# A change to a kernel

A Trainium2 kernel in raw Bass. Each change is traced through the code before it is run; then its result is given, and at the end why.

## The inputs

From the reference program:

~~~python
kernel_name = 'mk_flamingo_gated_d2_seqx_r8_7bd7d8'
~~~

The reference program's inputs, by name, type and shape:

~~~text
x: float32 [4, 256, 256]
ctx_2048: float32 [4, 256, 256]
g_xattn: float32 [2]
g_ffn: float32 [2]
L0_ffn_gate_w: float32 [256, 8]
L0_ffn_w1: float32 [8, 256, 128]
L0_ffn_b1: float32 [8, 128]
L0_ffn_w2: float32 [8, 128, 256]
L0_ffn_b2: float32 [8, 256]
L0_ffn_shared_w1: float32 [256, 256]
L0_ffn_shared_b1: float32 [256]
L0_ffn_shared_w2: float32 [256, 256]
L0_ffn_shared_b2: float32 [256]
L1_ffn_rw1: float32 [256, 128]
L1_ffn_rw2: float32 [128, 8]
L1_ffn_w1: float32 [8, 256, 1024]
L1_ffn_b1: float32 [8, 1024]
L1_ffn_w2: float32 [8, 1024, 256]
L1_ffn_b2: float32 [8, 256]
~~~

## The kernel

This version passes the check below. Parts that the changes do not touch are left out, as marked.

~~~python
from contextlib import ExitStack
import numpy as np
import concourse.bass as bass
from concourse import mybir
F32 = mybir.dt.float32
BF16 = mybir.dt.bfloat16
F16 = mybir.dt.float16
I32 = mybir.dt.int32
U32 = mybir.dt.uint32
ALU = mybir.AluOpType
ACT = mybir.ActivationFunctionType
AX = mybir.AxisListType
P = 128
# ... lines 14 to 17 left out
X_SCALE = 256.0
W_SCALE = 64.0
G_SCALE = 16.0
# ... lines 21 to 26 left out
    def __init__(self, sem, step=1):
        self.sem, self.step, self.n = sem, step, 0
# ... lines 29 to 32 left out
def flamingo(nc, x, ctx, ctx_t, gates2, gate_w, w1a, b1a, w2a, b2a, rw1, rw2, w1d, b1d, w2d, b2d, out):
    N, D = x.shape
    T = N // P
    KC = D // P
    E = gate_w.shape[2]
    B = 4
    S = N // B
    HT = T // 2
    CA = w1a.shape[1]
    with ExitStack() as stack:
        def sb(name, shape, dt):
            return stack.enter_context(nc.sbuf_tensor(name, shape, dt))
        def sem(name):
            return stack.enter_context(nc.semaphore(name))
        HEADS = 16
        DH = D // HEADS
        ROWS = len(Q_PART) * DH
        HID = w1d.shape[3]
        HC8 = HID // P
        PAIRS = 2 * N
        TILES = PAIRS // P + E - 1
# ... lines 54 to 58 left out
        k_parts = nc.dram_tensor("k_parts", [3, D, N], BF16).ap()
        W1_ = sb("W1", [P, 64 * 256], F32)
        arena = sb("arena", [P, 113 * 256], F32)
        def at(kb, shape, dt):
            size = 1
            for n in shape:
                size *= n
            words = size * mybir.dt.size(dt) // 4
            o = int(kb * 256)
            v = arena[:, o:o + words].bitcast(dt) if dt != F32 else arena[:, o:o + words]
            if len(shape) == 1:
                return v
            names = "abcd"[:len(shape)]
            return v.rearrange(f"p ({' '.join(names)}) -> p {' '.join(names)}",
                               **{c: n for c, n in zip(names, shape)})
        X = sb("X", [P, T, D], F32)
# ... lines 75 to 77 left out
        iota_e = sb("iota_e", [P, E], F32)
        g_raw = sb("g_raw", [P, 4], F32)
        tg = sb("tg", [P, 4], F32)
# ... lines 81 to 87 left out
        KS = W1_[:, 48 * 256:60 * 256].bitcast(BF16).rearrange("p (s k n) -> p s k n", s=3, k=KC)
        KR = W1_[:, 40 * 256:48 * 256].rearrange("p (k n) -> p k n", k=KC)
        CN = W1_[:, 32 * 256:40 * 256].rearrange("p (t d) -> p t d", t=T)
# ... lines 91 to 94 left out
        KST = [[K0[:, 0:HH], K0[:, HH:HEADS]], [K1[:, 0:HH], K1[:, HH:HEADS]], [K2[:, 0:HH], K2[:, HH:HEADS]],
# ... lines 96 to 102 left out
        VA = at(89, [T, HEADS, DH + 1], F32)
        SUFV = at(99, [T, D], F32)
        neg_mask = sb("neg_mask", [P, P], BF16)
        after = sb("after", [P, P], F32)
        ones = sb("ones", [P, P], F32)
# ... lines 108 to 116 left out
        WM = sb("WM", [P, 2, 2, HEADS], F32)
# ... lines 118 to 120 left out
        NUM = at(88, [D], F32)
        W1 = W1_[:, :].bitcast(F16).rearrange("p (e s k n) -> p e s k n", e=E, s=2, k=KC)
# ... lines 123 to 129 stand in the diff
        RHL = at(92, [2, N], F16)
        GROUPS, LANE = 4, 32
        GB16 = at(96, [HC8, E, LANE], F16)
# ... lines 133 to 135 left out
        XR = at(106, [2, ROW], U32)
# ... lines 137 to 140 left out
        XRG = XR.rearrange("p q w -> p (q w)").bitcast(F32).rearrange("p (q w) -> p q w", q=2)[:, :, D:ROW]
        XT = at(108.25, [2, KC, 2, P], F16)
# ... lines 143 to 158 stand in the diff
        WS = sb("WS", [P, 2], F32)
        GD = at(64, [2, HID], F32)
        GDL = at(88, [2, 2, HID], F16)
        RW1R = at(97.5, [KC, P], F32)
        RW1 = at(111, [2, KC, P], F16)
        RW2R = sb("RW2R", [P, E], F32)
        RW2 = sb("RW2", [P, 2, E], F16)
        B1D = sb("B1D", [P, E, HC8], F32)
        GB = sb("GB", [P, E, HC8], F32)
        GBH = sb("GBH", [P, E, HC8], F16)
        GBL = sb("GBL", [P, E, HC8], F16)
        before_b = sb("before_b", [P, P], BF16)
        ones_b = sb("ones_b", [P, P], BF16)
# ... lines 172 to 176 left out
        DTOP = sb("DTOP", [P, T, 8], F32)
        DTOPI = sb("DTOPI", [P, T, 8], U32)
        DTOPF = sb("DTOPF", [P, T, 2], F32)
# ... lines 180 to 192 stand in the diff
        CF = sb("CF", [P, T, 2, E], F32)
        WKD = sb("WKD", [P, 2, T], F32)
        CT = W1_[:, 24 * 256:32 * 256].rearrange("p (k n) -> p k n", k=KC)
# ... lines 196 to 199 left out
        VC = W1_[:, 12 * 256:16 * 256].rearrange("p (k n) -> p k n", k=KC)
# ... lines 201 to 206 left out
        GH = at(28, [CA, N], F32)
# ... lines 208 to 226 left out
        topi = DTOPI
        topf = DTOPF
        mask0 = CF[:, :, 0]
        mask1 = CF[:, :, 1]
# ... lines 231 to 236 left out
        gates3_t = at(97.5, [N // 2], BF16)[0:3 * (E + 1)]
        select = sb("select", [3 * (E + 1), E + 1], BF16)
# ... lines 239 to 244 stand in the diff
        s_ct = [sem(f"ctx_t_landed{i}") for i in range(2)]
        s_g = sem("layer_gates_landed")
# ... lines 247 to 315 left out
        s_pt = sem("exponentials_ready")
        s_pv = sem("values_product")
# ... lines 318 to 320 left out
        s_hv = sem("hidden_share_ready")
        s_obank = sem("o_banks_cleared")
# ... lines 323 to 328 stand in the diff
        s_wlo = sem("weights_low")
        s_wlate = sem("late_weights_low")
        s_dconst = sem("d_constants_made")
        s_rw = sem("router_weights_split")
        s_rwh = sem("router_weights_high")
        s_dhs = sem("d_ln_scaled")
        s_dhhi = sem("d_ln_high")
        s_dhl = sem("d_ln_split")
        s_dt_ps = sem("d_ln_transposed")
        s_dht = sem("d_ln_t_in_sbuf")
        s_r = sem("router_hidden_product")
        s_rg = sem("router_gelu")
        s_rhl = sem("router_hidden_split")
        s_dlg = sem("router_logits")
        s_dl = sem("router_logits_less_max")
        s_ex = sem("router_exponentials")
        s_m = sem("choice_masks")
        s_rank = sem("ranks_counted")
        s_ne01 = sem("choices_counted")
        s_warm = sem("exponential_table_loaded")
        s_gbz = sem("gelu_spread_cleared")
        s_slot = sem("slots_ready")
        s_eid = sem("tile_experts_ready")
        s_onehot = sem("slot_one_hots_ready")
# ... lines 353 to 362 left out
        s_gb = sem("gelu_of_b1")
        s_gb16 = sem("gelu_of_b1_spread")
# ... lines 365 to 385 left out
        ROUTED = [sum(c < E for _, c in UNITS[:n + 1]) for n in range(2 * CA)]
        UP_BANK = [n % 4 if n < CA else 2 + (n - CA) % 3 for n in range(2 * CA)]
        PRODUCT_BANK = (4, 5, 6, 7, 7, 5, 6, 4)
        DOWN_BANK = (2, 3, 5, 1, 3, 2, 4, 4)
        BLOCKS = 4 * E
        ORDER = ([("w1", e) for e in (0, 1, 2, 4, 5, 6)] + [("w2", e) for e in range(E // 2, E)]
# ... lines 392 to 399 stand in the diff
                return w1d[:, e, half], W1[:, e, 0, half], W1[:, e, 1, half]
            cs = slice(half * HC8 // 2, (half + 1) * HC8 // 2)
# ... lines 402 to 404 left out
        def _(sp):
# ... lines 406 to 409 left out
            for h in range(2):
                sp.dma_start(X[:, h * HT:(h + 1) * HT, :],
# ... lines 412 to 426 left out
            def load_k_stack(b):
                for r, s in enumerate(K_PART):
                    rows = slice(r * DH, (r + 1) * DH)
                    src = k_parts[s, :, b * S:(b + 1) * S].rearrange("(h d) n -> d h n", d=DH)
                    if b < B - 1:
                        sp.dma_start((K0, K1, K2)[b][rows], src).then_inc(s_kst[b], 16)
# ... lines 433 to 499 left out
        def _(pool):
# ... lines 501 to 564 left out
            def weights_low(i):
                _, hi, lo = weight_block(i)
                pool.wait_ge(s_whi, i + 1)
                for c in range(HID // D):
                    src = STG[:, i % 4, c * D:(c + 1) * D]
                    h, l = ((a[:, c * D:(c + 1) * D] if len(hi.shape) == 2 else a[:, c]) for a in (hi, lo))
                    ins = nc.gpsimd.tensor_tensor(l, src, h, ALU.subtract)
                ins.then_inc(s_wlo, 1)
# ... lines 573 to 592 left out
            nc.gpsimd.iota(iota_slot[:, :], [[P, TILES]], base=0, channel_multiplier=0,
                           allow_small_or_imprecise_dtypes=True).then_inc(s_dconst, 1)
            nc.gpsimd.iota(token1[:, :], [[P, T]], base=1, channel_multiplier=1,
                           allow_small_or_imprecise_dtypes=True).then_inc(s_dconst, 1)
            nc.gpsimd.iota(spare1[:, :], [[1, 1]], base=N + 1, channel_multiplier=1,
                           allow_small_or_imprecise_dtypes=True).then_inc(s_dconst, 1)
# ... lines 599 to 602 left out
            pool.wait_ge(s_dconst, 7)
# ... lines 604 to 617 left out
            weights_low(12)
            hidden_share(0)
            for i in C_BLOCKS[1]:
                weights_low(i)
            hidden_share(1)
            weights_low(C_BLOCKS[2][0])
            estimate_rstd(8, 0, 2)
            for i in C_BLOCKS[2][1:]:
# ... lines 626 to 642 stand in the diff
                    pool.wait_ge(s_xt_ps, j - 1)
                    pool.wait_ge(s_ws, j - 1)
# ... lines 645 to 647 left out
            def add_to_out(j):
# ... lines 649 to 655 left out
                pool.indirect_dma_start(out[:, :], bass.IndirectOffsetOnAxis(ap=SI[:, j:j + 1], axis=0),
                                        YS[:, j % 2], None, compute_op=ALU.add).then_inc(s_sc, 16)
# ... lines 658 to 665 left out
            pool.wait_ge(s_sc, 16 * TILES)
        @block.scalar
        def _(act):
# ... lines 669 to 674 left out
            nc.scalar.activation(tg[:, :], g_raw[:, :], ACT.Tanh).then_inc(s_tg, 1)
            def scale_ctx(h):
# ... lines 677 to 680 left out
                for k in range(KC):
                    for i in range(HT):
                        ins = nc.scalar.activation(VC[:, k, i * P:(i + 1) * P],
                                                   CT[:, k, (h * HT + i) * P:(h * HT + i + 1) * P], ACT.Copy,
                                                   scale=rw[:, h, k, i:i + 1])
                ins.then_inc(s_vc, 1)
            def scale_x(h):
                act.wait_ge(s_rx, h + 1)
                for i in range(HT):
                    for k in range(KC):
                        x = XC[:, i, k * P:(k + 1) * P]
                        ins = nc.scalar.activation(x, x, ACT.Copy, scale=rx[:, h * HT + i, k:k + 1])
                ins.then_inc(s_v, 1)
            def store_xq_t(h, src):
# ... lines 695 to 697 left out
                nc.scalar.activation(XQT.rearrange("p k n -> p (k n)"), src[:, :].bitcast(BF16),
# ... lines 699 to 706 left out
            nc.scalar.activation(GWA[:, 0].rearrange("p k e -> p (k e)"), GWR.rearrange("p k e -> p (k e)"), ACT.Copy,
                                 scale=W_SCALE).then_inc(s_act, 1)
# ... lines 709 to 714 stand in the diff
                    act.wait_ge(s_da, T)
                if i == 6:
                    act.wait_ge(s_va, 2)
                    act.wait_ge(s_suf_ps, T // 2)
                if i == 8:
                    act.wait_ge(s_kparts, 1)
                if i == 10:
                    act.wait_ge(s_kparts_out, 16 * KC)
                if i == 12:
                    act.wait_ge(s_down, T)
                if i == 20:
                    act.wait_ge(s_p2, 12)
                if i == 22:
                    act.wait_ge(s_qt_ps, 4 * B)
                if i == 24:
                    act.wait_ge(s_p2, 12 * B)
# ... lines 731 to 737 stand in the diff
            def weights_high(i):
                _, hi, _ = weight_block(i)
                act.wait_ge(s_wscaled, i + 1)
                src = STG[:, i % 4] if len(hi.shape) == 2 else STG[:, i % 4].rearrange("p (c d) -> p c d", d=D)
                nc.scalar.activation(hi, src, ACT.Copy).then_inc(s_whi, 1)
            def weights_split(i):
                weights_scale(i)
                weights_high(i)
# ... lines 746 to 758 left out
            def tanh_gap(h):
                act.wait_ge(s_z12, h + 1)
                nc.scalar.activation(th[:, h * HT:(h + 1) * HT], z12[:, h * HT:(h + 1) * HT], ACT.Tanh,
                                     scale=0.5 / (X_SCALE * W_SCALE)).then_inc(s_th, 1)
            def store_gates_t(h, src):
                act.wait_ge(s_gt_ps, h + 1)
                nc.scalar.activation(gates_t[:, h * 512:(h + 1) * 512], src[0:E + 1, :], ACT.Copy).then_inc(s_gt, 1)
            def hidden_gelu(n):
                h, c = UNITS[n]
                act.wait_ge(s_up, n + 1)
                if c >= E:
                    dst = GH[:, c, h * 512:(h + 1) * 512]
                else:
                    if ROUTED[n] > 2:
                        act.wait_ge(s_gg, ROUTED[n] - 2)
                    dst = G32[:, ROUTED[n] % 2]
                nc.scalar.activation(dst, bank[UP_BANK[n]][:, :], ACT.Gelu, bias=B1A[:, c:c + 1],
                                     scale=1.0 / (X_SCALE * W_SCALE)).then_inc(s_gelu, 1)
# ... lines 777 to 822 left out
            def hidden_weight(b):
# ... lines 824 to 826 left out
                nc.scalar.activation(WM[:, b % 2].rearrange("p i h -> p (i h)"),
                                     WZ[:, b % 2].rearrange("p i h -> p (i h)"), ACT.Exp,
                                     scale=0.25).then_inc(s_wm, 1)
            def exponentials(b, u):
                n = 12 * b + u
                act.wait_ge(s_p2, n + 1)
                if n >= 6:
                    act.wait_ge(s_pv, (n - 6) // 3 + 1)
                nc.scalar.activation(PT[:, n % 6], s2_bank[n % 2][:, :], ACT.Exp, scale=0.25).then_inc(s_pt, 1)
            def store_o(b, j):
                act.wait_ge(s_pv, 4 * b + 2 * j + 2)
# ... lines 838 to 840 left out
            def row_high(t):
                act.wait_ge(s_dhs, t + 1)
                nc.scalar.activation(DHL[:, t, 0], DHS[t], ACT.Copy).then_inc(s_dhhi, 1)
            def rows_t_out(j):
                act.wait_ge(s_dt_ps, j + 1)
                nc.scalar.activation(
                    DHT[:, :, :, j * 2 * P:(j + 1) * 2 * P].rearrange("p k s (t n) -> p t (k s) n", t=2),
                    bank[j % 2][:, :].bitcast(F16).rearrange("p (t a n) -> p t a n", t=2, n=P),
                    ACT.Copy).then_inc(s_dht, 1)
# ... lines 850 to 863 left out
            weights_scale(4)
# ... lines 865 to 876 stand in the diff
                for u in range(12):
                    if b + 1 < B:
                        for j in {0: (0, 1), 1: (2,), 2: (3,)}.get(u, ()):
                            store_q(b + 1, j)
                    if u == 8 and b + 1 < B:
                        store_minus_max(b + 1)
# ... lines 883 to 898 stand in the diff
                    if u in scale_at:
                        weights_scale(scale_at[u])
                    if u - 1 in scale_at:
                        weights_high(scale_at[u - 1])
# ... lines 903 to 932 stand in the diff
                act.wait_ge(s_xr[q], 16 * m + 16)
# ... lines 934 to 937 left out
                for hb in range(2):
                    for c in range(4 * hb, 4 * hb + 4):
# ... lines 940 to 942 left out
                        ins = nc.scalar.activation(x, x, ACT.Gelu, bias=B1D[:, e, c:c + 1],
                                                   scale=1.0 / (X_SCALE * W_SCALE))
                    ins.then_inc(s_dg, 1)
                for hb in range(2):
# ... lines 947 to 949 left out
                    nc.scalar.activation(GDL[:, q, 0, hb * 512:(hb + 1) * 512], GD[:, q, hb * 512:(hb + 1) * 512],
                                         ACT.Copy, scale=G_SCALE).then_inc(s_dgh, 1)
            def low_out(j, q, first=False):
# ... lines 953 to 956 left out
                nc.scalar.activation(YS[:, q], bank[6 + q][:, D:2 * D], ACT.Copy,
                                     scale=WS[:, q:q + 1]).then_inc(s_ysa, 1)
            act.wait_ge(s_eid, 1)
# ... lines 960 to 972 left out
        def _(pe):
            passes = ((0, 0), (0, 1), (1, 0))
# ... lines 975 to 1223 left out
            def transpose_rows(j):
                if j >= 2:
                    pe.wait_ge(s_dht, j - 1)
                v = bank[j % 2][:, :].bitcast(F16).rearrange("p (t k s n) -> p t k s n", t=2, k=KC, s=2)
                for i in range(2):
                    pe.wait_ge(s_dhl, 2 * j + i + 1)
                    for k in range(KC):
                        for s in range(2):
                            mm = nc.tensor.transpose(v[:, i, k, s], DHL[:, 2 * j + i, s, k * P:(k + 1) * P],
                                                     ident_h[:, :])
                mm.then_inc(s_dt_ps, 1)
# ... lines 1235 to 1264 left out
            for b in range(B):
                for u in range(12):
                    if 0 < b < B - 1 and u == 0:
                        transpose_q(b + 1, 2)
                    if b + 1 < B and u == 2:
# ... lines 1270 to 1274 left out
                    if b + 1 < B:
                        for m in SFM[u]:
# ... lines 1277 to 1284 stand in the diff
                    if b == 0 and u in (1, 4):
                        down(7, u // 4)
                if b + 2 < B:
                    transpose_q(b + 2, 0)
                    transpose_q(b + 2, 1)
# ... lines 1290 to 1313 stand in the diff
                nc.tensor.matmul(bank[5][:, 0:E], ones_b[:, :], MSB[:, t], start=t == 0, stop=t == T - 1)
            rank = bank[4][:, 0:T * E]
            nc.tensor.matmul(rank, before_b[:, :], MSB[:, :, :].rearrange("p t e -> p (t e)"),
                             start=True, stop=False, skip_group_check=True)
            for t in range(T - 1):
                mm = nc.tensor.matmul(rank[:, (t + 1) * E:].rearrange("p (t e) -> p t e", e=E), ones_b[:, :],
                                      MSB[:, t:t + 1].broadcast_to([P, T - 1 - t, E]), start=False,
                                      stop=t == T - 2, skip_group_check=True)
            mm.then_inc(s_rank, 1)
            pe.wait_ge(s_m, 2)
            for t in range(T):
                mm = nc.tensor.matmul(bank[3][:, 0:2 * E], ones_b[:, :],
# ... lines 1326 to 1333 stand in the diff
            def idle_outputs(n):
                if n:
                    pe.wait_ge(s_gb16, 2)
# ... lines 1337 to 1339 left out
                if True:
                    for c in range(HC8):
                        for s in range(2):
                            for g in range(GROUPS):
                                e = E // GROUPS * g + n
                                mm = nc.tensor.matmul(bank[7][LANE * g:LANE * (g + 1), 0:D], GB16[:, c, e], W2[:, e, c, s],
                                                 start=(n == 1 and c == 0 and s == 0),
                                                 stop=(n == 0 and c == HC8 - 1 and s == 1),
                                                 skip_group_check=True)
# ... lines 1349 to 1448 left out
        def _(dve):
            done = Count(s_dve)
            def step(instruction):
                dve.wait_ge(s_dve, done.on(instruction))
            def mark(instruction):
                return done.on(instruction)
            def here():
                dve.wait_ge(s_dve, done.n)
            v = nc.vector
            def ln_variance(h, n, size=HT):
                ts = slice(h * size, (h + 1) * size)
                for t in range(h * size, (h + 1) * size):
                    mark(v.bn_stats(stats[:, t], X[:, t]))
                here()
                for t in range(h * size, (h + 1) * size):
                    mark(v.bn_aggr(mv[:, t], stats[:, t]))
                here()
                v.tensor_scalar(ve[:, ts], mv[:, ts, 1], EPS, None, ALU.add).then_inc(s_ve, 1)
# ... lines 1467 to 1689 left out
            def maximum(b, u):
# ... lines 1691 to 1695 left out
                v.tensor_reduce(MX[:, b % 2, i, h0:h0 + nh], s1_bank[n % 2][:, :].rearrange("p (h n) -> p h n", h=nh),
                                AX.X, ALU.max).then_inc(s_mx, 1)
            def minus_maximum(b):
# ... lines 1699 to 1710 left out
                v.tensor_tensor(NMP[:, :, 2], NMR2[:, :, :], NMP[:, :, 1], ALU.subtract).then_inc(s_nmp, 1)
            def attention_out(b, i):
                t = 2 * b + i
                dve.wait_ge(s_wm, b + 1)
                step(v.tensor_scalar(DENR[:, :], WM[:, b % 2, i], hidden_n[:, i:i + 1], None, ALU.mult))
                dve.wait_ge(s_o_ps, t + 1)
                o = ot_bank[:, :].rearrange("p (h c) -> p h c", c=32)
                step(v.tensor_tensor(DEN[:, :], o[:, :, DH], DENR[:, :], ALU.add))
                step(v.reciprocal(DENR[:, :], DEN[:, :]))
                dve.wait_ge(s_hv, t + 1)
                num = NUM[:, :].rearrange("p (h d) -> p h d", h=HEADS)
                v.tensor_tensor(num, o[:, :, 0:DH], HV[:, i].rearrange("p (h d) -> p h d", h=HEADS),
                                ALU.add).then_inc(s_o_used, 1)
                dve.wait_ge(s_o_used, t + 1)
                step(v.tensor_tensor(num, num, DENR[:, :].unsqueeze(2).broadcast_to([P, HEADS, DH]), ALU.mult))
                step(v.scalar_tensor_tensor(out=X[:, t], in0=NUM[:, :], scalar=tg[:, 1:2], in1=X[:, t],
# ... lines 1727 to 1732 stand in the diff
            def row_low(t):
                dve.wait_ge(s_dhhi, t + 1)
                v.tensor_tensor(DHL[:, t, 1], DHS[t], DHL[:, t, 0], ALU.subtract).then_inc(s_dhl, 1)
# ... lines 1736 to 1766 left out
                maximum(0, u)
            minus_maximum(0)
# ... lines 1769 to 1774 stand in the diff
                else:
                    add_down(6)
# ... lines 1777 to 1779 left out
                if b:
                    attention_out(b - 1, 1)
                if b == 0:
                    add_down(7)
                    dve.wait_ge(s_down_used, T)
                    ln_variance(3, 7, 2)
                if b + 2 < B:
                    ln_rstd(b + 2, b + 6, 1.0, 2)
                    attention_q(b + 2)
                else:
# ... lines 1790 to 1795 stand in the diff
                                   in0=RW1R.rearrange("p k h -> p (k h)"), scalar=W_SCALE,
                                   in1=RW1[:, 0].rearrange("p k h -> p (k h)"),
# ... lines 1798 to 1840 stand in the diff
            mark(v.tensor_tensor(DTOPF[:, :, 1], PR[:, :, E], DTOPF[:, :, 0], ALU.mult))
            step(v.tensor_scalar(RS[:, :], DTOPF[:, :, 0], tg[:, 3:4], 1.0 / (G_SCALE * W_SCALE), ALU.mult, ALU.mult))
# ... lines 1843 to 1893 stand in the diff
            here()
            for i in D_BLOCKS[-2:]:
                _, hi, lo = weight_block(i)
                dve.wait_ge(s_whi, i + 1)
                v.tensor_tensor(lo, STG[:, i % 4].rearrange("p (c d) -> p c d", d=D), hi,
                                ALU.subtract).then_inc(s_wlate, 1)
# ... lines 1900 to 1906 left out
            def idle_outputs_out():
                dve.wait_ge(s_cg, 1)
                v.tensor_scalar(BX[:, :], bank[7][:, 0:D], 1.0 / (G_SCALE * W_SCALE), None,
                                ALU.mult).then_inc(s_cg_sb, 1)
                dve.wait_ge(s_cf_ps, 1)
                for h in range(2):
# ... lines 1913 to 1919 stand in the diff
                    dve.wait_ge(s_base, t // 2 + 1)
                    v.scalar_tensor_tensor(out=X[:, t], in0=bank[7 if t % 4 < 2 else 1][:, t % 2 * D:(t % 2 + 1) * D],
                                           scalar=tg[:, 3:4], in1=X[:, t], op0=ALU.mult,
                                           op1=ALU.add).then_inc(s_base_used, 1)
            def add_halves(j, q, first=False):
# ... lines 1925 to 1927 left out
                for hb in range(UP_BANKS):
# ... lines 1929 to 1931 left out
                    v.tensor_reduce(half, o, AX.X, ALU.add).then_inc(s_dadd, 1)
            def split_hidden(j, q, hb):
                dve.wait_ge(s_dgh, 2 * j + hb + 1)
                hi, lo = (GDL[:, q, s, hb * 512:(hb + 1) * 512] for s in range(2))
                v.scalar_tensor_tensor(out=lo, in0=GD[:, q, hb * 512:(hb + 1) * 512], scalar=G_SCALE, in1=hi,
                                       op0=ALU.mult, op1=ALU.subtract).then_inc(s_dgl, 1)
            def tile_out(j, q):
                dve.wait_ge(s_ysa, j + 1)
                v.scalar_tensor_tensor(out=YS[:, q], in0=bank[6 + q][:, 0:D], scalar=WS[:, q:q + 1], in1=YS[:, q],
                                       op0=ALU.mult, op1=ALU.add).then_inc(s_ys, 1)
# ... lines 1942 to 1999 left out
    shape = inputs["x"].shape
# ... lines 2001 to 2012 left out
~~~

## The check

Each version is built for the chip and then run in the instruction-level simulator with its race detector on. The run must end, and the outputs must be finite and agree with the reference within bounds. A version can fail by a data race, a semaphore race, a deadlock, NaN or inf, wrong values, a read of memory that it has not written, or a refusal by the build. The simulator fills memory that was never written with NaN and refuses most reads of bytes that still belong to an earlier tile. The race detector takes semaphore waits and drains, with what follows from them, as order. Queue order serves between TensorE's matmuls and transposes, except in the row-tile case below; on another engine it does not order a compute instruction's write after an earlier compute instruction's read, whatever the distance. It also counts as data races, when nothing orders them, two engines on one PSUM bank and 32-partition quadrant, reads included; two matmuls from different row tiles of one tiling mode into one bank and quadrant; and two Pool instructions in which different Q7 cores both read or both write the same 16 partitions, the cores being counted from each operand's start partition. A wait on an engine's compute instruction covers its earlier compute instructions. Most reads of SBUF or PSUM bytes last written under another tensor's name are refused, padding included.

## Change 1, to the kernel above

~~~diff
--- before.py
+++ after.py
@@ -123,7 +123,6 @@
         W2 = at(0, [E, HC8, 2, D], F16)
         STG = sb("STG", [P, 4, HID], F32)
         DHS0, DHS1 = at(84, [HT, D], F32), at(76, [HT, D], F32)
-        DHS = [DHS0[:, t] for t in range(HT)] + [DHS1[:, t] for t in range(HT)]
         DHL = at(68, [T, 2, D], F16)
         DHT = at(0, [KC, 2, N], F16)
         R32 = at(88, [N], F32)
@@ -143,16 +142,12 @@
         YS = at(110.25, [2, D], F32)
         AOH = at(88, [2 * T, P], F16)
         BOH = at(92, [2 * T, TILES], F16)
-        EOF_ = at(94.5, [TILES, E], F32)
         SIZ = at(95.375, [TILES], F32)
         iota_p = sb("iota_p", [P, P], F16)
         iota_slot = sb("iota_slot", [P, TILES], F32)
         token1 = sb("token1", [P, T], F32)
         spare1 = sb("spare1", [P, 1], F32)
         fold = sb("fold", [P, 2 * E], F32)
-        SMOD = sb("SMOD", [P, T, 2], U32)
-        SMODF = sb("SMODF", [P, T, 2], F32)
-        SDIVF = sb("SDIVF", [P, T, 2], F32)
         DWE = at(95.75, [T, E], F32)
         GI = sb("GI", [P, TILES], U32)
         SI = sb("SI", [P, TILES], U32)
@@ -180,13 +175,8 @@
         M01 = at(112.5, [T, 2, E], F32)
         M01B = sb("M01B", [P, T, 2, E], BF16)
         MSB = sb("MSB", [P, T, E], BF16)
-        NT = sb("NT", [P, E], U32)
         ENDT = sb("ENDT", [P, E + 1], F32)
-        SLOTQ = sb("SLOTQ", [P, T, E], F32)
-        SLOTM = sb("SLOTM", [P, T, 2, E], F32)
-        SLOT = sb("SLOT", [P, T, 2], U32)
         IDLE = at(94, [T, 2, E], F32)
-        EIDF = sb("EIDF", [P, TILES], F32)
         EID = sb("EID", [P, TILES], I32)
         ACTV = sb("ACTV", [P, 2, E], F32)
         COEF = sb("COEF", [P, T, 3 * E], F32)
@@ -239,6 +229,30 @@
         bank = [stack.enter_context(nc.psum_tensor(f"bank{i}", [P, 512], F32)) for i in range(8)]
         s1_bank, s2_bank, ot_bank, o_bank, qt_bank = bank[0:2], bank[2:4], bank[4], bank[5:7], bank[7]
         T_BANK = (s1_bank[0], s1_bank[1], qt_bank, qt_bank)
+        DHS = ([DHS0[:, t] for t in range(HT)] + [DHS1[:, t] for t in range(HT - 2)]
+               + [bank[2][:, i * D:(i + 1) * D] for i in range(2)])
+        taken = [2 * E]
+        def scratch(shape, dt=F32):
+            size = 1
+            for n in shape:
+                size *= n
+            o, taken[0] = taken[0], taken[0] + size
+            a = bank[3][:, o:o + size].bitcast(dt) if dt != F32 else bank[3][:, o:o + size]
+            if len(shape) == 1:
+                return a
+            names = "abc"[:len(shape)]
+            return a.rearrange(f"p ({' '.join(names)}) -> p {' '.join(names)}", **dict(zip(names, shape)))
+        SLOTM = scratch([T, 2, E])
+        SLOTQ = scratch([T, E])
+        SLOT = scratch([T, 2], U32)
+        SMOD = scratch([T, 2], U32)
+        SDIV = scratch([T, 2], U32)
+        NT = scratch([E], U32)
+        iota_e_ps = scratch([E])
+        iota_slot_ps = scratch([TILES])
+        EIDF = scratch([TILES])
+        EOF_ = bank[0][:, 0:TILES * E].rearrange("p (t e) -> p t e", e=E)
+        BOHF = bank[0][:, 0:2 * T * TILES].rearrange("p (i b) -> p i b", b=TILES)
         up_bank = bank[2:6]
         UP_BANKS = len(up_bank)
         s_x = [sem(f"x_landed{i}") for i in range(2)]
@@ -323,6 +337,7 @@
         s_zero = sem("zeros_made")
         s_fill = sem("spare_rows_cleared")
         s_dw_small = sem("d_small_weights_landed")
+        s_b1d = sem("tile_biases_landed")
         s_stg = [sem(f"weights_landed{i}") for i in range(4)]
         s_wscaled = sem("weights_scaled")
         s_whi = sem("weights_high")
@@ -392,8 +407,12 @@
                  + [("w1", E - 1), ("w1", 3), ("w2", 1), ("w2", 2), ("w2", 3), ("w2", 0)])
         W1_BLOCKS = 24
         C_BLOCKS = [range(10, 13), range(13, 16), range(16, 19), range(19, 21)]
-        SCALE_AT = ((1, 4, 8), (2, 5, 8), (2, 5, 8), (2, 5))
+        SCALE_AT = ((1, 4, 8), (2, 5, 8), (2, 5, 8), (3, 6))
+        ROW_HIGH_AT = {1: 0, 2: 1, 5: 2, 8: 3, 9: 4, 10: 5}
         D_BLOCKS = range(21, BLOCKS)
+        ROUTER = ((slice(0, 512), slice(512, 1024), slice(0, 512)),
+                  (slice(512, 768), slice(256, 512), slice(0, 256)),
+                  (slice(768, 1024), slice(0, 256), slice(256, 512)))
         def weight_block(i):
             (which, e), half = ORDER[i // 2], i % 2
             if which == "w1":
@@ -626,17 +645,15 @@
                 weights_low(i)
             hidden_share(2)
             estimate_rstd(9, 1, 2)
-            weights_low(C_BLOCKS[3][0])
             hidden_share(3)
             estimate_rstd(10, 2, 2)
-            weights_low(C_BLOCKS[3][1])
+            for i in C_BLOCKS[3]:
+                weights_low(i)
             estimate_rstd(11, 3, 2)
-            weights_low(D_BLOCKS[0])
-            for i in D_BLOCKS[1:4]:
-                weights_low(i)
-            pool.wait_ge(s_pv, 4 * B)
+            pool.wait_ge(s_rw, 2)
+            pool.wait_ge(s_hv, T)
             nc.gpsimd.memset(GB16.rearrange("p c e x -> p (c e x)").bitcast(F32), 0.0).then_inc(s_gbz, 1)
-            for i in D_BLOCKS[4:-2]:
+            for i in D_BLOCKS[:-2]:
                 weights_low(i)
             def gather_rows(j):
                 if j >= 2:
@@ -709,6 +726,7 @@
             act.wait_ge(s_w1raw, 16)
             nc.scalar.activation(W1A[:, 0].rearrange("p c k h -> p (c k h)"), WRAW, ACT.Copy,
                                  scale=W_SCALE).then_inc(s_act, 1)
+            act.dma_start(B1D[:, :, :], b1d).then_inc(s_b1d, 16)
             store_xq_t(0, bank[0])
             def weights_scale(i):
                 if i == 0:
@@ -731,7 +749,7 @@
                 if i == 26:
                     act.wait_ge(s_pv, 4 * B)
                 if i == 30:
-                    act.wait_ge(s_r, 2)
+                    act.wait_ge(s_r, 3)
                 src = STG[:, i % 4]
                 act.wait_ge(s_stg[i % 4], 16 * (i // 4 + 1))
                 nc.scalar.activation(src, src, ACT.Copy, scale=W_SCALE).then_inc(s_wscaled, 1)
@@ -865,12 +883,13 @@
             hidden_gelu(CA + 8)
             weights_high(4)
             hidden_gelu(CA + 9)
+            act.wait_ge(s_b1d, 16)
+            nc.scalar.activation(GB[:, :, :], B1D[:, :, :], ACT.Gelu).then_inc(s_gb, 1)
             repeat_parts(1)
             for i in range(5, 10):
                 weights_split(i)
             store_minus_max(0)
             hidden_weight(0)
-            act.dma_start(B1D[:, :, :], b1d).then_inc(s_dw_small, 16)
             act.dma_start(RW2R[:, :], rw2).then_inc(s_dw_small, 16)
             for b in range(B):
                 scale_at = dict(zip(SCALE_AT[b], C_BLOCKS[b]))
@@ -883,16 +902,16 @@
                     exponentials(b, u)
                     if b == 0 and u == 0:
                         act.dma_start(RW1R, rw1).then_inc(s_dw_small, 16)
-                    if b == B - 1 and u < HT:
-                        row_high(u)
-                    if b == B - 1 and u in (7, 10):
-                        rows_t_out(u // 10)
+                    if b == B - 1 and u in ROW_HIGH_AT:
+                        row_high(ROW_HIGH_AT[u])
+                    if b == B - 1 and u in (7, 11):
+                        rows_t_out(u // 11)
                     if u == 8:
                         store_o(b, 0)
                     if u == 9 and b + 1 < B:
                         hidden_weight(b + 1)
                     if b == B - 2 and u == 11:
-                        act.wait_ge(s_dw_small, 48)
+                        act.wait_ge(s_dw_small, 32)
                         for src, dst in ((RW1R.rearrange("p k h -> p (k h)"), RW1[:, 0].rearrange("p k h -> p (k h)")),
                                          (RW2R[:, :], RW2[:, 0])):
                             nc.scalar.activation(dst, src, ACT.Copy, scale=W_SCALE).then_inc(s_rwh, 1)
@@ -903,30 +922,35 @@
                 if b + 2 < B:
                     repeat_parts(b + 2)
                 store_o(b, 1)
+            def router_gelu(part):
+                cols, dst, src = ROUTER[part]
+                act.wait_ge(s_r, part + 1)
+                nc.scalar.activation(R32[:, dst], bank[(7, 5, 5)[part]][:, src], ACT.Gelu,
+                                     scale=1.0 / (X_SCALE * W_SCALE)).then_inc(s_rg, 1)
+            rows_t_out(2)
+            weights_split(D_BLOCKS[0])
+            weights_scale(D_BLOCKS[1])
+            router_gelu(0)
+            router_gelu(1)
+            for t in range(T - 2, T):
+                row_high(t)
+            weights_high(D_BLOCKS[1])
+            rows_t_out(3)
+            weights_scale(D_BLOCKS[2])
+            router_gelu(2)
+            nc.scalar.activation(WM[:, 0, 0, 0:2], tg[:, 0:2], ACT.Exp).then_inc(s_warm, 1)
+            weights_high(D_BLOCKS[2])
             act.wait_ge(s_hv, T)
             act.dma_start(B24[2 * E:3 * E, :], b2d).then_inc(s_dw_small, 16)
-            for i in D_BLOCKS[:3]:
-                weights_split(i)
-            for t in range(HT, T):
-                row_high(t)
-            for j in range(2, 4):
-                rows_t_out(j)
-            for h in range(2):
-                act.wait_ge(s_r, h + 1)
-                nc.scalar.activation(R32[:, h * 512:(h + 1) * 512], bank[4 + h][:, :], ACT.Gelu,
-                                     scale=1.0 / (X_SCALE * W_SCALE)).then_inc(s_rg, 1)
-                (weights_high if h else weights_scale)(D_BLOCKS[3])
-            nc.scalar.activation(WM[:, 0, 0, 0:2], tg[:, 0:2], ACT.Exp).then_inc(s_warm, 1)
             act.wait_ge(s_dl, 2)
             act.wait_ge(s_warm, 1)
             nc.scalar.activation(PR[:, :, :], GAP[:, :, :], ACT.Exp,
                                  scale=1.0 / (G_SCALE * W_SCALE)).then_inc(s_ex, 1)
-            nc.scalar.activation(GB[:, :, :], B1D[:, :, :], ACT.Gelu).then_inc(s_gb, 1)
-            weights_split(D_BLOCKS[4])
+            weights_split(D_BLOCKS[3])
             act.wait_ge(s_dwe, 1)
             act.dma_start(token_rows[:, D:ROW].rearrange("(t p) e -> p t e", p=P),
                           DWE[:, :, :].bitcast(U32)).then_inc(s_rows, 16)
-            for i in D_BLOCKS[5:]:
+            for i in D_BLOCKS[4:]:
                 weights_split(i)
             def tile_gelu(j, q, m, first=False):
                 e = act.value_load(EID[0:1, bass.ds(j, 1)], min_val=0, max_val=E - 1)
@@ -1277,8 +1301,8 @@
                             scores_for_max(b + 1, m)
                     if b + 1 < B and u == 8:
                         transpose_minus_max(b + 1)
-                    if b == B - 1 and u in (6, 9):
-                        transpose_rows(u // 9)
+                    if b == B - 1 and u in (6, 10):
+                        transpose_rows(u // 10)
                     scores_by_key(b, u)
                     if u % 3 == 2 and u >= 5:
                         weighted_values(b, u // 3 - 1)
@@ -1290,24 +1314,33 @@
                 weighted_values(b, 3)
             for i in range(2):
                 transpose_o(B - 1, i)
-            for j in range(2, 4):
-                transpose_rows(j)
-            pe.wait_ge(s_rw, 2)
-            for h in range(2):
-                pe.wait_ge(s_dht, 2 * h + 2)
+            def router_hidden(part):
+                cols, _, dst = ROUTER[part]
+                pe.wait_ge(s_dht, part + 2)
                 n = 0
                 for a, b in passes:
                     for k in range(KC):
-                        mm = nc.tensor.matmul(bank[4 + h][:, :], RW1[:, b, k], DHT[:, k, a, h * 512:(h + 1) * 512],
-                                              start=(n == 0), stop=(n == 5))
+                        mm = nc.tensor.matmul(bank[(7, 5, 5)[part]][:, dst], RW1[:, b, k], DHT[:, k, a, cols],
+                                              start=(n == 0), stop=(n == 5), skip_group_check=True)
                         n += 1
                 mm.then_inc(s_r, 1)
-            for t in range(T):
-                pe.wait_ge(s_rhl, t // HT + 1)
-                for n, (a, b) in enumerate(passes):
-                    mm = nc.tensor.matmul(bank[6][:, t * E:(t + 1) * E], RHL[:, a, t * P:(t + 1) * P], RW2[:, b],
-                                          start=(n == 0), stop=(n == 2))
-            mm.then_inc(s_dlg, 1)
+            def router_logits(part):
+                cols = ROUTER[part][0]
+                pe.wait_ge(s_rhl, part + 1)
+                for t in range(cols.start // P, cols.stop // P):
+                    for n, (a, b) in enumerate(passes):
+                        mm = nc.tensor.matmul(bank[6][:, t * E:(t + 1) * E], RHL[:, a, t * P:(t + 1) * P], RW2[:, b],
+                                              start=(n == 0), stop=(n == 2), skip_group_check=True)
+                mm.then_inc(s_dlg, 1)
+            transpose_rows(2)
+            pe.wait_ge(s_rw, 2)
+            router_hidden(0)
+            router_hidden(1)
+            transpose_rows(3)
+            router_logits(0)
+            router_hidden(2)
+            router_logits(1)
+            router_logits(2)
             pe.wait_ge(s_m, 1)
             pe.wait_ge(s_dconst, 7)
             for t in range(T):
@@ -1326,8 +1359,8 @@
                                       M01B[:, t].rearrange("p k e -> p (k e)"), start=t == 0, stop=t == T - 1)
             mm.then_inc(s_ne01, 1)
             for i in range(2 * T):
-                if i % 4 == 0:
-                    pe.wait_ge(s_onehot, 2 + i // 4)
+                if i % T == 0:
+                    pe.wait_ge(s_onehot, 2 + i // T)
                 mm = nc.tensor.matmul(bank[6][:, T * E:T * E + TILES], AOH[:, i], BOH[:, i],
                                       start=i == 0, stop=i == 2 * T - 1)
             mm.then_inc(s_inv, 1)
@@ -1727,6 +1760,8 @@
                                             op0=ALU.mult, op1=ALU.add))
             def scaled_rows(g):
                 ln_rstd(g, 8 + g, X_SCALE, 2)
+                if g == 3:
+                    dve.wait_ge(s_pt, 12 * B)
                 for t in (2 * g, 2 * g + 1):
                     v.tensor_scalar(DHS[t], X[:, t], mv[:, t, 0:1], rstd[:, t:t + 1],
                                     ALU.subtract, ALU.mult).then_inc(s_dhs, 1)
@@ -1769,6 +1804,10 @@
             add_down(5)
             dve.wait_ge(s_down_used, 6)
             ln_variance(2, 6, 2)
+            dve.wait_ge(s_gb, 1)
+            step(v.tensor_scalar(GBH[:, :, :], GB[:, :, :], G_SCALE, None, ALU.mult))
+            mark(v.scalar_tensor_tensor(out=GBL[:, :, :], in0=GB[:, :, :], scalar=G_SCALE, in1=GBH[:, :, :],
+                                        op0=ALU.mult, op1=ALU.subtract))
             for b in range(B - 1):
                 if b:
                     attention_out(b - 1, 0)
@@ -1790,6 +1829,11 @@
                     ln_variance(0, 8, 2)
             ln_variance(1, 9, 2)
             scaled_rows(0)
+            attention_out(B - 2, 0)
+            for t in range(2):
+                row_low(t)
+            attention_out(B - 2, 1)
+            ln_variance(2, 10, 2)
             scaled_rows(1)
             dve.wait_ge(s_rwh, 2)
             v.scalar_tensor_tensor(out=RW1[:, 1].rearrange("p k h -> p (k h)"),
@@ -1798,43 +1842,60 @@
                                    op0=ALU.mult, op1=ALU.subtract).then_inc(s_rw, 1)
             v.scalar_tensor_tensor(out=RW2[:, 1], in0=RW2R[:, :], scalar=W_SCALE, in1=RW2[:, 0],
                                    op0=ALU.mult, op1=ALU.subtract).then_inc(s_rw, 1)
-            for i in range(2):
-                attention_out(B - 2, i)
-            ln_variance(2, 10, 2)
-            for t in range(HT):
+            for t in range(2, 4):
                 row_low(t)
             scaled_rows(2)
+            for t in range(4, 6):
+                row_low(t)
+            dve.wait_ge(s_pt, 12 * B)
+            dve.wait_ge(s_dconst, 7)
+            mark(v.tensor_copy(iota_e_ps, iota_e[:, :]))
+            mark(v.tensor_copy(iota_slot_ps, iota_slot[:, :]))
             for i in range(2):
                 attention_out(B - 1, i)
             ln_variance(3, 11, 2)
             scaled_rows(3)
-            for t in range(HT, T):
+            for t in range(6, 8):
                 row_low(t)
-            for h in range(2):
-                dve.wait_ge(s_rg, h + 1)
-                hi, lo = (RHL[:, s, h * 512:(h + 1) * 512] for s in range(2))
-                src = R32[:, h * 512:(h + 1) * 512]
-                step(v.tensor_scalar(hi, src, G_SCALE, None, ALU.mult))
-                v.scalar_tensor_tensor(out=lo, in0=src, scalar=G_SCALE, in1=hi,
+            def router_split(part):
+                cols, src, _ = ROUTER[part]
+                dve.wait_ge(s_rg, part + 1)
+                hi, lo = (RHL[:, s, cols] for s in range(2))
+                step(v.tensor_scalar(hi, R32[:, src], G_SCALE, None, ALU.mult))
+                v.scalar_tensor_tensor(out=lo, in0=R32[:, src], scalar=G_SCALE, in1=hi,
                                        op0=ALU.mult, op1=ALU.subtract).then_inc(s_rhl, 1)
-            dve.wait_ge(s_dlg, 1)
             logit = bank[6][:, 0:T * E].rearrange("p (t e) -> p t e", e=E)
-            for t in range(T):
-                mark(v.max(DTOP[:, t], logit[:, t]))
-            here()
+            def largest(part):
+                dve.wait_ge(s_dlg, part + 1)
+                cols = ROUTER[part][0]
+                for t in range(cols.start // P, cols.stop // P):
+                    mark(v.max(DTOP[:, t], logit[:, t]))
+                here()
+            def places(part):
+                cols = ROUTER[part][0]
+                for t in range(cols.start // P, cols.stop // P):
+                    mark(v.max_index(DTOPI[:, t], DTOP[:, t], logit[:, t]))
+            router_split(0)
+            router_split(1)
+            largest(0)
+            places(0)
+            largest(1)
+            router_split(2)
+            places(1)
+            largest(2)
             v.tensor_tensor(GAP[:, :, 0:E], logit, DTOP[:, :, 0:1].broadcast_to([P, T, E]),
                             ALU.subtract).then_inc(s_dl, 1)
             v.tensor_tensor(GAP[:, :, E], DTOP[:, :, 1], DTOP[:, :, 0], ALU.subtract).then_inc(s_dl, 1)
-            for t in range(T):
-                mark(v.max_index(DTOPI[:, t], DTOP[:, t], logit[:, t]))
+            places(2)
             here()
             for k in range(2):
-                mark(v.tensor_tensor(M01[:, :, k], iota_e[:, :].unsqueeze(1).broadcast_to([P, T, E]),
+                mark(v.tensor_tensor(M01[:, :, k], iota_e_ps.unsqueeze(1).broadcast_to([P, T, E]),
                                      DTOPI[:, :, k:k + 1].broadcast_to([P, T, E]), ALU.is_equal))
             here()
-            v.tensor_tensor(MSB[:, :, :], M01[:, :, 0], M01[:, :, 1], ALU.add).then_inc(s_m, 1)
+            with nc.allow_low_precision("zeros and ones"):
+                v.tensor_reduce(MSB[:, :, :], M01.rearrange("p t k e -> p t e k"), AX.X, ALU.add).then_inc(s_m, 1)
             v.tensor_copy(M01B[:, :, :, :].rearrange("p t k e -> p (t k e)"),
-                          M01[:, :, :, :].rearrange("p t k e -> p (t k e)")).then_inc(s_m, 1)
+                          M01.rearrange("p t k e -> p (t k e)")).then_inc(s_m, 1)
             dve.wait_ge(s_ex, 1)
             step(v.tensor_reduce(LM[:, :], PR[:, :, 0:E], AX.X, ALU.add))
             step(v.reciprocal(DTOPF[:, :, 0], LM[:, :]))
@@ -1843,51 +1904,45 @@
             v.tensor_tensor(DWE[:, :, :], PR[:, :, 0:E], RS[:, :].unsqueeze(2).broadcast_to([P, T, E]),
                             ALU.mult).then_inc(s_dwe, 1)
             dve.wait_ge(s_rank, 1)
-            step(v.tensor_scalar(NT[:, :], bank[5][:, 0:E], float(P - 1), None, ALU.add))
-            step(v.tensor_scalar(NT[:, :], NT[:, :], 0xFF80, None, ALU.bitwise_and))
-            dve.wait_ge(s_dconst, 7)
-            step(v.tensor_tensor_scan(ENDT[:, 1:E + 1], ones[:, 0:E], NT[:, :], 0.0, ALU.mult, ALU.add))
-            step(v.tensor_tensor(SLOTQ[:, :, :], bank[4][:, 0:T * E].rearrange("p (t e) -> p t e", e=E),
+            step(v.tensor_scalar(NT, bank[5][:, 0:E], float(P - 1), None, ALU.add))
+            step(v.tensor_scalar(NT, NT, 0xFF80, None, ALU.bitwise_and))
+            step(v.tensor_tensor_scan(ENDT[:, 1:E + 1], ones[:, 0:E], NT, 0.0, ALU.mult, ALU.add))
+            mark(v.tensor_tensor(EOF_, iota_slot_ps.unsqueeze(2).broadcast_to([P, TILES, E]),
+                                 ENDT[:, 1:E + 1].unsqueeze(1).broadcast_to([P, TILES, E]), ALU.is_ge))
+            step(v.tensor_tensor(SLOTQ, bank[4][:, 0:T * E].rearrange("p (t e) -> p t e", e=E),
                                  ENDT[:, 0:E].unsqueeze(1).broadcast_to([P, T, E]), ALU.add))
-            step(v.tensor_tensor(SLOTM[:, :, :, :], M01[:, :, :, :],
-                                 SLOTQ[:, :, :].unsqueeze(2).broadcast_to([P, T, 2, E]), ALU.mult))
+            mark(v.tensor_reduce(EIDF, EOF_, AX.X, ALU.add))
+            step(v.tensor_tensor(SLOTM, M01, SLOTQ.unsqueeze(2).broadcast_to([P, T, 2, E]), ALU.mult))
+            v.tensor_scalar(EID[:, :], EIDF, float(E - 1), None, ALU.min).then_inc(s_eid, 1)
             with nc.allow_low_precision("slot numbers are below 2 ** 12"):
-                step(v.tensor_reduce(SLOT[:, :, :], SLOTM[:, :, :, :], AX.X, ALU.add))
-            step(v.tensor_scalar(SMOD[:, :, :], SLOT[:, :, :], P - 1, None, ALU.bitwise_and))
-            mark(v.tensor_copy(SMODF[:, :, :], SMOD[:, :, :]))
-            step(v.tensor_tensor(SDIVF[:, :, :], SLOT[:, :, :], SMOD[:, :, :], ALU.subtract))
-            flat2 = lambda a: a[:, :, :].rearrange("p t k -> p (t k)")
-            v.tensor_tensor(BOH, iota_slot[:, :].unsqueeze(1).broadcast_to([P, 2 * T, TILES]),
-                            flat2(SDIVF).unsqueeze(2).broadcast_to([P, 2 * T, TILES]), ALU.is_equal).then_inc(s_onehot, 1)
-            for i in range(2 * T):
-                ins = v.tensor_scalar(AOH[:, i], iota_p[:, :], SMODF[:, i // 2, i % 2:i % 2 + 1],
-                                      token1[:, i // 2:i // 2 + 1], ALU.is_equal, ALU.mult)
-                if i % 4 == 3:
-                    ins.then_inc(s_onehot, 1)
-            step(v.tensor_tensor(EOF_, iota_slot[:, :].unsqueeze(2).broadcast_to([P, TILES, E]),
-                                 ENDT[:, 1:E + 1].unsqueeze(1).broadcast_to([P, TILES, E]), ALU.is_ge))
-            step(v.tensor_reduce(EIDF[:, :], EOF_, AX.X, ALU.add))
-            v.tensor_scalar(EID[:, :], EIDF[:, :], float(E - 1), None, ALU.min).then_inc(s_eid, 1)
+                step(v.tensor_reduce(SLOT, SLOTM, AX.X, ALU.add))
+            mark(v.tensor_scalar(SDIV, SLOT, 0xFF80, None, ALU.bitwise_and))
+            step(v.tensor_scalar(SMOD, SLOT, P - 1, None, ALU.bitwise_and))
+            flat2 = lambda a: a.rearrange("p t k -> p (t k)")
+            step(v.tensor_tensor(BOHF, iota_slot[:, :].unsqueeze(1).broadcast_to([P, 2 * T, TILES]),
+                                 flat2(SDIV).unsqueeze(2).broadcast_to([P, 2 * T, TILES]), ALU.is_equal))
+            v.tensor_tensor(BOH.rearrange("p (t k) b -> p t (k b)", k=2), BOHF.rearrange("p (t k) b -> p t (k b)", k=2),
+                            token1[:, :].unsqueeze(2).broadcast_to([P, T, 2 * TILES]), ALU.mult).then_inc(s_onehot, 1)
+            for i in range(0, 2 * T, T):
+                v.tensor_tensor(AOH[:, i:i + T], iota_p[:, :].unsqueeze(1).broadcast_to([P, T, P]),
+                                flat2(SMOD)[:, i:i + T].unsqueeze(2).broadcast_to([P, T, P]),
+                                ALU.is_equal).then_inc(s_onehot, 1)
+            dve.wait_ge(s_gbz, 1)
+            for s, part in enumerate((GBH, GBL)):
+                spread = GB16.rearrange("p c e x -> p c (e x)")[:, :, s * E::LANE + 1]
+                v.tensor_copy(spread, part[:, :, :].rearrange("p e c -> p c e")).then_inc(s_gb16, 1)
             dve.wait_ge(s_inv, 1)
             slot_token1 = bank[6][:, T * E:T * E + TILES]
             v.tensor_scalar(GI[:, :], slot_token1, -1.0, 0.0, ALU.add, ALU.max).then_inc(s_gi, 1)
             step(v.tensor_scalar(SIZ, slot_token1, 0.0, spare1[:, 0:1], ALU.is_equal, ALU.mult))
             v.scalar_tensor_tensor(out=SI[:, :], in0=slot_token1, scalar=-1.0, in1=SIZ,
                                    op0=ALU.add, op1=ALU.add).then_inc(s_gi, 1)
-            dve.wait_ge(s_gb, 1)
-            step(v.tensor_scalar(GBH[:, :, :], GB[:, :, :], G_SCALE, None, ALU.mult))
-            step(v.scalar_tensor_tensor(out=GBL[:, :, :], in0=GB[:, :, :], scalar=G_SCALE, in1=GBH[:, :, :],
-                                        op0=ALU.mult, op1=ALU.subtract))
-            dve.wait_ge(s_gbz, 1)
-            for s, part in enumerate((GBH, GBL)):
-                spread = GB16.rearrange("p c e x -> p c (e x)")[:, :, s * E::LANE + 1]
-                v.tensor_copy(spread, part[:, :, :].rearrange("p e c -> p c e")).then_inc(s_gb16, 1)
             dve.wait_ge(s_ne01, 1)
             step(v.tensor_scalar(ACTV[:, :, :].rearrange("p k e -> p (k e)"), bank[3][:, 0:2 * E], 0.0, None, ALU.is_gt))
             chosen = DTOPF[:, :, :].unsqueeze(3).broadcast_to([P, T, 2, E])
-            mark(v.tensor_tensor(SLOTM[:, :, :, :], M01[:, :, :, :], chosen, ALU.mult))
+            mark(v.tensor_tensor(SLOTM, M01, chosen, ALU.mult))
             step(v.tensor_tensor(CF[:, :, :, :], ACTV[:, :, :].unsqueeze(1).broadcast_to([P, T, 2, E]), chosen, ALU.mult))
-            step(v.tensor_tensor(IDLE[:, :, :, :], CF[:, :, :, :], SLOTM[:, :, :, :], ALU.subtract))
+            step(v.tensor_tensor(IDLE[:, :, :, :], CF[:, :, :, :], SLOTM, ALU.subtract))
             for r in range(2):
                 mark(v.tensor_tensor(COEF[:, :, r * E:(r + 1) * E], IDLE[:, :, 0], IDLE[:, :, 1], ALU.add))
             v.tensor_tensor(COEF[:, :, 2 * E:3 * E], CF[:, :, 0], CF[:, :, 1], ALU.add).then_inc(s_coef, 1)
@@ -1913,7 +1968,7 @@
                     v.tensor_copy(COEF_T[0:3 * E, h * 512:(h + 1) * 512], bank[(1, 6)[h]][0:3 * E, :]
                                   ).then_inc(s_cf, 1)
                 dve.wait_ge(s_ce, 1)
-                dve.wait_ge(s_dw_small, 64)
+                dve.wait_ge(s_dw_small, 48)
                 v.tensor_copy(B24[0:2 * E, :], bank[7][0:2 * E, D:2 * D]).then_inc(s_ce_sb, 1)
             def add_idle_shares():
                 for t in range(T):
~~~

### Trace

1. Hunks in order.
- `DHS[6:8]`, `EOF_`, `SMOD`, `NT`, `SLOT*`, `EIDF` leave SBUF. `DHS[6:8]` go to bank[2]; `scratch` goes to bank[3] from column 2E; `EOF_` and `BOHF` go to bank[0].
- New `s_b1d`; `SCALE_AT[3]` = (3, 6); `ROW_HIGH_AT`; `ROUTER` in three parts.
- Pool: `weights_low` reordered; the GB16 memset waits on `s_rw` 2 and `s_hv` T in place of `s_pv` 4B.
- ACT: the B1D load moves early; i == 30 waits `s_r` 3; the Gelu of B1D moves early; `s_dw_small` 48 becomes 32; new tail with `router_gelu` reading banks 7, 5, 5.
- PE: `transpose_rows` at u = 6, 10; `router_hidden` into banks 7, 5, 5; `router_logits` into bank[6] by part; `s_onehot` waits every T.
- DVE: `scaled_rows(3)` waits `s_pt`; GBH/GBL early; rows reordered; iota copies into bank[3]; `router_split`, `largest`, `places`; slot arithmetic rewritten; `s_dw_small` 64 becomes 48.

2. Sizes. `gates_t` halves of 512 give N = 1024, T = 8. CN (8·256 words = T·D) gives D = 256, KC = 2. `E // GROUPS` and w1 index `E - 1` beside 0..6 give E = 8, so TILES = 16 + 7 = 23, BLOCKS = 32. Scratch: 16 + 128 + 64 + 16 + 16 + 16 + 8 + 8 + 23 + 23 = 318 ≤ 512. `BOHF` takes 16·23 = 368, `EOF_` 184, two DHS rows 512. All fit, and all of them are 4-byte types.

3. Semaphore counts. `s_dw_small`: RW2R and RW1R give 32 before the wait at b = 2, u = 11; B24 gives 48. The B24 DMA is issued later on the same ACT queue, so only those two loads can meet 32. `s_onehot`: BOH gives 1, AOH halves give 2 and 3; PE waits 2 at i = 0 and 3 at i = 8. `s_r`, `s_rg`, `s_rhl`, `s_dlg` each reach 3. These agree.

4. Two PSUM tensor inputs on DVE? M01 is SBUF, so `SLOTM` has one (`SLOTQ`). `EOF_` has `iota_slot_ps` with SBUF `ENDT`; `SLOTQ` has bank[4] with `ENDT`; `BOHF` has SBUF `iota_slot` with `SDIV`; `IDLE` has `CF` with `SLOTM`; the scan has `ones` with `NT`; `row_low(6)` has bank[2] with `DHL`. One each. No Pool or DMA operand moved to PSUM among the printed lines.

5. Deadlock at b = 3? ACT `row_high` 0, 1 at u = 1, 2; DVE `row_low` 0, 1; PE `transpose_rows(0)` at u = 6 needs `s_dhl` 2; ACT `rows_t_out(0)` at u = 7. Rows 2, 3 at u = 5, 8 feed `transpose_rows(1)` at u = 10 and `rows_t_out(1)` at u = 11. In the tail PE part 2 needs `s_dht` 4, which needs `transpose_rows(3)`, `s_dhl` 8, `row_high(7)` and `s_dhs` 8; ACT reaches `row_high(6)` after `router_gelu(1)`, whose `s_r` 2 needs only `s_dht` 3. No cycle in the printed lines. The waits of `estimate_rstd` and `ln_rstd` are left out.

6. bank[2], two engines. Its latest earlier readers are the exponentials, closed by `dve.wait_ge(s_pt, 12 * B)`. DVE writes rows 6 and 7 (`s_dhs` 7, 8). ACT `row_high(6)` waits only `s_dhs` 7 and reads bank[2] columns 0:256 on all quadrants. DVE's write of row 7 into columns 256:512 of the same bank is the next instruction, with no wait between. Does another edge order ACT's read after that write? Before `row_high(6)`, ACT's latest waits are `s_r` 2 (PE has seen `s_dhl` 6, `s_rw` 2, `s_dht` 3) and weight waits. None implies `s_dhs` 8, since `scaled_rows(3)` follows those increments in DVE order. The Trainium skill, page "PSUM — Partial Sum Buffer", states that two engines on one bank and quadrant collide even at disjoint columns, reads included, and that guards must go by bank. So `row_high(6)` and the write of `DHS[7]` are unordered.

7. Same bank, next pair. `row_low(6)` waits `s_dhhi` 7 and reads `DHS[6]` in bank[2]; ACT `row_high(7)` reads `DHS[7]` in bank[2] and increments to 8. DVE has not waited for 8, and ACT waits for no `s_dhl`. A second unordered pair, read against read.

8. bank[5]. `router_hidden(1)` writes columns 0:256; `router_gelu(1)` reads them after `s_r` 2. `router_hidden(2)` writes 256:512 after `s_dht` 4, which comes from `rows_t_out(3)`, later on ACT than `router_gelu(1)`; a wait on an engine's compute instruction covers its earlier compute instructions. Closed. The earlier use as `o_bank[0]` is read by `store_o`, earlier on ACT than `rows_t_out(2)`, and part 1 waits `s_dht` 3.

9. bank[6]. `router_logits(1)` waits `s_rhl` 2, incremented by `router_split(1)`, which stands before `largest(0)` in DVE order. `largest(0)` waits `s_dlg` 1 and reads columns 0:32, `places(0)` too. PE's writes to columns 32:48 are neither before nor after those reads: DVE waits `s_dlg` 2 only at `largest(1)`. Likewise `router_logits(2)` waits `s_rhl` 3 from `router_split(2)`, and `places(1)` comes after that split. Two more unordered pairs on one bank, later than step 6.

10. R32 reuse. `router_gelu(2)` writes R32 0:256, read by `router_split(0)`. It waits `s_r` 3, and PE waited `s_rhl` 1 in `router_logits(0)` before part 2. Ordered through that chain.

11. bank[3]. The iota copies follow `s_pt` 48 and `s_dconst` 7. PE's `s_ne01` matmuls write columns 0:16 after `s_m` 2. DVE writes `NT` into bank[3] after `s_rank` 1, which is incremented before those matmuls; `s_ne01` is waited for only after `s_inv`. The `NT`, `SLOTQ`, `SLOT` accesses therefore overlap PE's writes without order. A further conflict.

12. bank[0]. `BOHF` overwrites `EOF_`; the `EIDF` reduce is marked and covered by the following `step`. The last ACT read of bank[0], `rows_t_out(2)`, precedes the router chain DVE waits on. Fine.

13. Operands. `SDIV` and `SMOD` are U32 inputs converted to fp32, values below 4096, exact. The fp16 `BOH` holds tokens up to 1024, exact. The bf16 reduce into `MSB` carries `allow_low_precision`. `iota_e_ps`, `iota_slot_ps` are written under the bank name before their reads, covered by later `step` waits. GB16 at 96 to 100 KiB overlaps RW1R, whose last read increments `s_rw`; the other tenants' readers are partly left out.

14. Weighing. Counts, space and printed operands hold. The detector judges by order, so the missing edges show on every schedule. First met is bank[2] (steps 6, 7), then bank[6] (step 9), then bank[3] (step 11). A build refusal would come earlier but no printed line shows one. The forecast is a data race as a PSUM bank conflict.

Verdict before the run: it fails with a data race (chance of passing: 5 in 100).

### Result

The version failed with a data race.

~~~text
PsumBankConflict: PSUM bank conflict (core 0): Activation READ(bank2) and the earlier DVE WRITE(bank2) both use PSUM bank 2, partitions 0-31, and nothing orders them: the earlier instruction is DVE instruction #493 and engine Activation is only synchronized with DVE instructions through #492.
Prior Instruction I-6703 : DVE TensorScalarPtr out=[dt.float32@bank2_set+256:[[512, 128], [1, 256]]] in=[dt.float32@X_set+1792:[[2048, 128], [1, 256]], dt.float32@mv_set+14:[[16, 128], [1, 1]], dt.float32@rstd_set+7:[[8, 128], [1, 1]]] op0=AluOpType.subtract reverse0=False op1=AluOpType.mult reverse1=False apply_transpose=False is_tensor_scalar_addr=False is_scalar_tensor_tensor=False is_tensor_tensor_scan=False negate_second_output=False  update:S[d_ln_scaled]++1
Current Instruction I-1464 : ACT Activation wait:S[d_ln_scaled]>=7 out=[dt.float16@arena_set+37888:[[57856, 128], [1, 256]]] in=[dt.float32@bank2_set:[[512, 128], [1, 256]], 0, 1, 0] func=ActivationFunctionType.Copy  update:S[d_ln_high]++1
~~~

## Trying a fix

Step 6 found it: DVE #493, `d_ln_scaled` 8, writes `bank2_set+256`; Activation waits only `>=7`, covering #492. Both rows must precede either engine's reads. Steps 7, 9 and 11 name the same slip for `row_low(6)`, bank[6] and bank[3]; those are mended too.

~~~diff
--- before.py
+++ after.py
@@ -858,5 +858,5 @@
                 nc.scalar.activation(OT[:, j], o_bank[j][:, :], ACT.Copy).then_inc(s_ot, 1)
             def row_high(t):
-                act.wait_ge(s_dhs, t + 1)
+                act.wait_ge(s_dhs, T if t >= T - 2 else t + 1)
                 nc.scalar.activation(DHL[:, t, 0], DHS[t], ACT.Copy).then_inc(s_dhhi, 1)
             def rows_t_out(j):
@@ -1330,5 +1330,6 @@
                 for t in range(cols.start // P, cols.stop // P):
                     for n, (a, b) in enumerate(passes):
-                        mm = nc.tensor.matmul(bank[6][:, t * E:(t + 1) * E], RHL[:, a, t * P:(t + 1) * P], RW2[:, b],
+                        mm = nc.tensor.matmul(bank[(6, 4, 7)[part]][:, t * E:(t + 1) * E],
+                                              RHL[:, a, t * P:(t + 1) * P], RW2[:, b],
                                               start=(n == 0), stop=(n == 2), skip_group_check=True)
                 mm.then_inc(s_dlg, 1)
@@ -1767,5 +1768,5 @@
                                     ALU.subtract, ALU.mult).then_inc(s_dhs, 1)
             def row_low(t):
-                dve.wait_ge(s_dhhi, t + 1)
+                dve.wait_ge(s_dhhi, T if t >= T - 2 else t + 1)
                 v.tensor_tensor(DHL[:, t, 1], DHS[t], DHL[:, t, 0], ALU.subtract).then_inc(s_dhl, 1)
             choose_gates(1, bank[4])
@@ -1865,15 +1866,15 @@
                 v.scalar_tensor_tensor(out=lo, in0=R32[:, src], scalar=G_SCALE, in1=hi,
                                        op0=ALU.mult, op1=ALU.subtract).then_inc(s_rhl, 1)
-            logit = bank[6][:, 0:T * E].rearrange("p (t e) -> p t e", e=E)
+            logit = [bank[i][:, 0:T * E].rearrange("p (t e) -> p t e", e=E) for i in (6, 4, 7)]
             def largest(part):
                 dve.wait_ge(s_dlg, part + 1)
                 cols = ROUTER[part][0]
                 for t in range(cols.start // P, cols.stop // P):
-                    mark(v.max(DTOP[:, t], logit[:, t]))
+                    mark(v.max(DTOP[:, t], logit[part][:, t]))
                 here()
             def places(part):
                 cols = ROUTER[part][0]
                 for t in range(cols.start // P, cols.stop // P):
-                    mark(v.max_index(DTOPI[:, t], DTOP[:, t], logit[:, t]))
+                    mark(v.max_index(DTOPI[:, t], DTOP[:, t], logit[part][:, t]))
             router_split(0)
             router_split(1)
@@ -1884,6 +1885,13 @@
             places(1)
             largest(2)
-            v.tensor_tensor(GAP[:, :, 0:E], logit, DTOP[:, :, 0:1].broadcast_to([P, T, E]),
-                            ALU.subtract).then_inc(s_dl, 1)
+            for part in range(3):
+                cols = ROUTER[part][0]
+                ts = slice(cols.start // P, cols.stop // P)
+                ins = v.tensor_tensor(GAP[:, ts, 0:E], logit[part][:, ts],
+                                      DTOP[:, ts, 0:1].broadcast_to([P, ts.stop - ts.start, E]), ALU.subtract)
+                if part < 2:
+                    mark(ins)
+                else:
+                    ins.then_inc(s_dl, 1)
             v.tensor_tensor(GAP[:, :, E], DTOP[:, :, 1], DTOP[:, :, 0], ALU.subtract).then_inc(s_dl, 1)
             places(2)
@@ -1905,4 +1913,5 @@
                             ALU.mult).then_inc(s_dwe, 1)
             dve.wait_ge(s_rank, 1)
+            dve.wait_ge(s_ne01, 1)
             step(v.tensor_scalar(NT, bank[5][:, 0:E], float(P - 1), None, ALU.add))
             step(v.tensor_scalar(NT, NT, 0xFF80, None, ALU.bitwise_and))
~~~

ACT reads bank[2] after both row writes, and DVE after both ACT reads. Logit parts get banks 6, 4 and 7, free by `s_rhl`; `s_m` orders their reads before `rank`. `s_ne01` precedes `NT` and needs only `s_m` 2, so no cycle appears. `s_dl` still reaches 2. The risks are left-out users of these banks, likely the expert tiles, and any fault that the first one hid. Chance of passing: 72 in 100.

The patched version passed the check.

The run confirms that the edits together clear the check; the patched version was not run on a chip. They cure the fault and keep all three router parts. Given up are `row_high(6)` beside row 7's write, `row_low(6)` beside `row_high(7)`, and `NT` before the `s_ne01` matmuls; another bank for those matmuls would spare the last. No run tested the bank[6] and bank[3] hunks alone.

"Both rows must precede either engine's reads" is too strong. Separate banks would also serve. For the reported pair, so would a row 7 write held until ACT has read row 6; the reads of step 7 would still need an order of their own.

## Why change 1 failed

The rule comes from the run's message and from the Trainium skill, page "PSUM — Partial Sum Buffer": two engines on one bank and quadrant collide even at disjoint columns. The passing kernel had the same per-row waits, but `DHS` lay in SBUF, where these ACT and DVE accesses to disjoint bytes need no order.

A chip would be harmed when the accesses overlap: that page reports error 1004 and mostly wrong reads.

The trace in hindsight. Step 6 decided it, and the run reported exactly its pair. Step 10 is false in its premise: `ROUTER` gives the three parts disjoint columns of R32 (512:1024, 256:512, 0:256), so `router_split(0)` does not read 0:256 and nothing is reused; its finding of no hazard stands.

Steps 5 and 12 rested on left-out lines: the `estimate_rstd` and `ln_rstd` waits, and other users of bank[0]. Step 13 did so for the GB16 tenants. The first run shows that the build accepted the new PSUM operands of steps 4 and 13. The conflicts of steps 7, 9 and 11 were never reported by a run, since the check stopped earlier; the patched version changes the lines behind all three, and it passed.

To carry over. When per-row buffers move from SBUF into PSUM, check that each access is ordered against every access by another engine to the same bank and quadrant, not only to its own columns; a per-row count that sufficed in SBUF may not suffice when two rows share a bank.
